# A change to a kernel

A Trainium2 kernel in raw Bass. Each change is traced through the code before it is run; then its result is given, and at the end why.

## The inputs

From the reference program:

~~~python
kernel_name = 'mk_adj_ffn_d1_adj_r2_c0cf47'
_drawn_inputs = setup_inputs
def setup_inputs(seed: int=0):
    np.random.seed(seed)
    _w = jnp.asarray
    def _rec_inputs():
        import jax
        import jax.numpy as jnp
        _gk = jax.random.key(seed)
        x = 7.22e-05 + 1 * jax.random.normal(jax.random.fold_in(_gk, 1), (64, 128, 512), jnp.float32)
        _a = jax.random.bernoulli(jax.random.fold_in(_gk, 2), 0.125, (64, 128, 128))
        _a = jnp.logical_or(_a, jnp.swapaxes(_a, -1, -2))
        _a = jnp.logical_or(_a, jnp.eye(128, dtype=bool))
        _af = _a.astype(jnp.float32)
        _af = _af * jax.random.uniform(jax.random.fold_in(_gk, 3), (64, 128, 128), jnp.float32, 0.05, 4.42607)
        adj = _af
        return (x, adj)
    x, adj = _rec_inputs()
    def _L0_gnn_setup():
        import jax, jax.numpy as jnp
        import numpy as np
        NUM_HEADS = 16
        key = jax.random.key(seed)
        ks = jax.random.split(key, 7)
        B, N, D = (16, 256, 512)
        return {'x': jax.random.normal(ks[0], (B, N, D), dtype=jnp.float32), 'spatial_encoding': jax.random.normal(ks[1], (B, N, N), dtype=jnp.float32), 'edge_encoding': jax.random.normal(ks[2], (B, N, N), dtype=jnp.float32), 'Wq': jax.random.normal(ks[3], (D, D), dtype=jnp.float32) * D ** (-0.5), 'Wk': jax.random.normal(ks[4], (D, D), dtype=jnp.float32) * D ** (-0.5), 'Wv': jax.random.normal(ks[5], (D, D), dtype=jnp.float32) * D ** (-0.5), 'Wo': jax.random.normal(ks[6], (D, D), dtype=jnp.float32) * D ** (-0.5)}
    _L0_gnn_all = _L0_gnn_setup()
    _L0_gnn_in = {k: v for k, v in _L0_gnn_all.items() if k in ('Wq', 'Wk', 'Wv', 'Wo')}
    del _L0_gnn_all
    def _L0_ffn_setup():
        import jax, jax.numpy as jnp
        import numpy as np
        B, S, D, E, K = (4, 1024, 512, 8, 2)
        EPS, W_THRES, TEMP = (0.0001, 0.1, 1.0)
        key = jax.random.key(seed)
        k1, k2, k3, k4, k5 = jax.random.split(key, 5)
        x = jax.random.normal(k1, (B, S, D), dtype=jnp.float32)
        gate_W = jax.random.normal(k2, (D, E), dtype=jnp.float32) * 0.02
        gate_b = jnp.zeros((E,), dtype=jnp.float32)
        expert_W = jax.random.normal(k3, (E, D, D), dtype=jnp.float32) * 0.02
        expert_b = jnp.zeros((E, D), dtype=jnp.float32)
        return {'x': x, 'gate_W': gate_W, 'gate_b': gate_b, 'expert_W': expert_W, 'expert_b': expert_b}
    _L0_ffn_all = _L0_ffn_setup()
    _L0_ffn_in = {k: v for k, v in _L0_ffn_all.items() if k in ('gate_W', 'gate_b', 'expert_W', 'expert_b')}
    del _L0_ffn_all
    return {'x': x, 'adj': adj, 'L0_gnn_Wq': _L0_gnn_in['Wq'], 'L0_gnn_Wk': _L0_gnn_in['Wk'], 'L0_gnn_Wv': _L0_gnn_in['Wv'], 'L0_gnn_Wo': _L0_gnn_in['Wo'], 'L0_ffn_gate_W': _L0_ffn_in['gate_W'], 'L0_ffn_gate_b': _L0_ffn_in['gate_b'], 'L0_ffn_expert_W': _L0_ffn_in['expert_W'], 'L0_ffn_expert_b': _L0_ffn_in['expert_b']}
def setup_inputs(seed=0):
    import zlib
    import numpy as np
    out = dict(_drawn_inputs(seed))
    spreads = {'L0_ffn_gate_b': (0.0, 0.1), 'L0_ffn_expert_b': (0.0, 0.1)}
    factors = {}
    for name, (base, spread) in spreads.items():
        noise = np.random.default_rng([zlib.crc32(name.encode()), seed]).standard_normal(out[name].shape)
        drawn = base * np.exp(spread * noise) if base else spread * noise
        out[name] = jnp.asarray(drawn.astype(out[name].dtype))
    for name, factor in factors.items():
        out[name] = (out[name] * factor).astype(out[name].dtype)
    return out
~~~

## The kernel

This version passes the check below. Parts that the changes do not touch are left out, as marked.

~~~python
import numpy as np
import concourse.bass as bass
from concourse import mybir
from contextlib import ExitStack
P = 128
B = 64
D = 512
DC = D // P
H = 16
HD = D // H
HC = P // HD
E = 8
K = 2
SCALE = float(D) ** -0.5
LN_EPS = 1e-5
GATE_EPS = 1e-4
W_THRES = 0.1
BIG = 3e38
# ... lines 19 to 26 left out
C_ID, C_SEL, C_REV, C_BASE, C_ROW, C_TRI = 0, P, P + E, P + E + 2 * E, P + 2 * E + 2 * E, P + 4 * E + 1
# ... lines 28 to 32 left out
C_ALL = C_DUM + E
class Item:
    def __init__(self, g, per, off, n):
        self.g, self.per, self.off, self.n = g, per, off, n
# ... lines 37 to 47 left out
def build(nc, x, adj, WqT, WkT, WvT, WoT, gate_W, gate_b, expert_W, expert_b, consts, out):
# ... lines 49 to 53 left out
    with top:
        def sb(stack, name, shape, dt=f32):
            return stack.enter_context(nc.sbuf_tensor(name, shape, dt))
        def pb(stack, name, shape, dt=f32):
            return stack.enter_context(nc.psum_tensor(name, shape, dt))
        def sem(name):
            return top.enter_context(nc.semaphore(name))
        def sems(name, n):
            return [sem(f"{name}{i}") for i in range(n)]
        const = sb(top, "const", [P, C_ALL])
        ident = const[:, C_ID:C_ID + P]
# ... lines 65 to 72 left out
        const_in, ident_in = sem("const_in"), sem("ident_in")
# ... lines 74 to 76 left out
def phase_a(nc, v):
    f32, f32r, bf16, i32 = v["f32"], v["f32r"], v["bf16"], v["i32"]
    ALU, ACT, AX = v["ALU"], v["ACT"], v["AX"]
    sem, sems = v["sem"], v["sems"]
    const, ident, fill, ends, zero_tile, tab = v["const"], v["ident"], v["fill"], v["ends"], v["zero_tile"], v["tab"]
    const_in, ident_in, fill_done = v["const_in"], v["ident_in"], v["fill_done"]
# ... lines 83 to 85 left out
    with mem:
        def sb(name, shape, dt=f32):
            return v["sb"](mem, name, shape, dt)
# ... lines 89 to 106 stand in the diff
        half = sb("half", [P, 2])
        xin = sb("xin", [P, 4, D])
        xres = sb("xres", [P, 2, D])
        bias = sb("bias", [P, 4, P])
        prob = sb("prob", [P, 2, DC, HC, P])
        nmax, amax, rsum, rinv = (sb(n, [P, 2, H]) for n in ("nmax", "amax", "rsum", "rinv"))
        oT = sb("oT", [P, DC, P])
# ... lines 114 to 125 stand in the diff
        m1, m2, kmax, den, e2 = (sb(n, [P, 2]) for n in ("m1", "m2", "kmax", "den", "e2"))
        wgt = sb("wgt", [P, K, 2])
# ... lines 128 to 134 left out
        ps_s = [pb("ps_s0"), pb("ps_s1")]
        ps_t = pb("ps_t")
        ps_o = pb("ps_o")
# ... lines 138 to 146 stand in the diff
        x_in, bias_in = sems("x_in", 4), sems("bias_in", 4)
        xres_in, x1_out = sems("xres_in", 2), sems("x1_out", 2)
        kd_out, qd_out = sem("kd_out"), sem("qd_out")
        qs_in, ks_in = sems("qs_in", 2), sems("ks_in", 2)
        spare_out, padded, tab_step = sem("spare_out"), sem("padded"), sem("tab_step")
        bias_done = sem("bias_done")
# ... lines 153 to 159 stand in the diff
        s_full, s_read, absmax_done, exp_done = sem("s_full"), sem("s_read"), sem("absmax_done"), sem("exp_done")
# ... lines 161 to 168 stand in the diff
        raw_in, we_hi_done, we_lo_done, ebias_in = sems("raw_in", E), sem("we_hi_done"), sem("we_lo_done"), sem("ebias_in")
        pool_held = sem("pool_held")
        dve_held, sp_held = sem("dve_held"), sem("sp_held")
        FIRST, LAST = -6, B + 7
        ok = lambda b: 0 <= b < B
        okp = lambda p: 0 <= p < B // 2
        def big(t, c):
            p = t // 2
            if t < 3 and t % 2:
                c = {0: 1, 1: 3}.get(c, 0) if t < 0 else {1: 1, 2: 3}.get(c, 0)
            kind, n, part = ([("Q", p + 1, 0), ("Q", p + 1, 1), ("V", p + 1, 0), ("V", p + 1, 1)],
                             [("O", t - 3, 0), ("K", p + 2, 0), ("O", t - 2, 0), ("K", p + 2, 1)])[t % 2][c]
            return (kind, n, part) if (ok(n) if kind == "O" else okp(n)) else None
# ... lines 182 to 196 stand in the diff
            while s >= 4 * FIRST:
                if unit := of(s // 4, s % 4):
                    return unit
                s -= every
            return None
# ... lines 202 to 204 left out
        def stage(n):
            return vv[:, :, :] if n == "v" else prob[:, 1 if n == "q" else 0].rearrange("p c h m -> p c (h m)")
        HALF = [slice(0, D // 2), slice(D // 2, D)]
        SPLITS = {"k": 2, "q": 1, "v": 1, "o": 1}
# ... lines 209 to 215 stand in the diff
        block = mem.enter_context(nc.Block())
        @block.sync
        def _(sp):
            def hold(semaphore, value):
                sp.wait_ge(semaphore, value)
                sp.sem_inc(sp_held, 1)
# ... lines 222 to 261 left out
            def adjacency_in(b):
                if b >= 4:
                    hold(s_read, 4 * (b - 4) + 4)
                sp.dma_start(bias[:, b % 4, :], adj[b]).then_inc(bias_in[b % 4], 16)
            rows_in(0)
            rows_in(1)
            sp.dma_start(const[:, C_ID:C_ID + P], v["consts"][:, C_ID:C_ID + P]).then_inc(ident_in, 16)
            for i, o in enumerate(HALF):
                sp.dma_start(stage("k")[:, :, o], wide["k"][:, :, o]).then_inc(stage_in["k"][i], 16)
            sp.dma_start(const[:, P:C_ALL], v["consts"][:, P:C_ALL]).then_inc(const_in, 16)
            rows_in(2)
# ... lines 273 to 280 stand in the diff
            hold(w_lo_done["k"], SPLITS["k"])
            sp.dma_start(stage("o"), wide["o"]).then_inc(stage_in["o"][0], 16)
# ... lines 283 to 345 left out
        def _(pe):
            mm = nc.tensor.matmul
            def three(out_, lhs_hi, lhs_lo, rhs_hi, rhs_lo, first, last):
                mm(out_, lhs_hi, rhs_hi, start=first, stop=False)
                mm(out_, lhs_hi, rhs_lo, start=False, stop=False)
                return mm(out_, lhs_lo, rhs_hi, start=False, stop=last)
            def wait_bank(before):
                if before:
                    pe.wait_ge(*emptied(before))
            def transposes(t, c):
# ... lines 356 to 375 stand in the diff
                    return
                kind, n, part = unit
                bank, r = ps_p[c % 2], n % 2
# ... lines 379 to 396 stand in the diff
                        pe.wait_ge(xT_lo_done, 2 * n + 2)
                    w = kind.lower()
                    if n == 0:
                        pe.wait_ge(w_lo_done[w], part + 1 if kind == "K" else SPLITS[w])
                    wait_bank(before_in(big, 2, t, c))
                    for oc in range(2):
                        o = P * (2 * part + oc)
                        for i in range(DC):
                            last = three(bank[:, 2 * P * oc:2 * P * oc + 2 * P], w_hi[w][:, i, o:o + P], w_lo[w][:, i, o:o + P],
                                         xT_hi[:, r, i, :], xT_lo[:, r, i, :], i == 0, i == DC - 1)
                    last.then_inc(K_full if kind == "K" else Q_full, 1)
            def scores(b, c):
                n, r = DC * b + c, b % 2
                if c == 0:
                    pe.wait_ge(ks_in[r], STACK * (b // 2 + 1))
                    pe.wait_ge(qs_in[r], STACK * (b // 2 + 1))
                if n >= 2:
                    pe.wait_ge(s_read, n - 1)
                for h in range(HC):
                    last = mm(ps_s[c % 2][:, P * h:P * h + P], qs[:, r, h, c, :], ks[:, r, h, c, :], start=True, stop=True)
                last.then_inc(s_full, 1)
            def transpose_probs(b, c):
                n = DC * b + c
# ... lines 420 to 422 left out
                for h in range(HC):
                    last = nc.tensor.transpose(ps_t[:, P * h:P * h + P], prob[:, b % 2, c, h, :], ident)
                last.then_inc(pT_full, 1)
            def times_v(b, c):
                n = DC * b + c
                pe.wait_ge(pT_done, n + 1)
                if c == 0:
# ... lines 430 to 476 stand in the diff
        @block.scalar
        def _(act):
            def matrix_hi(n, part=0):
# ... lines 480 to 489 stand in the diff
                    act.dma_start(x_lists[at:at + P, D:W], spare_end[:, i, :]).then_inc(spare_out, 16)
                act.dma_start(out[T + P * i:T + P * i + P, :], zero_tile[:, 0:D]).then_inc(spare_out, 16)
            def halves(tile, part, bank):
                return (tile[:, :, 2 * part:2 * part + 2, :].rearrange("p g c t -> p c g t"),
                        bank[:, :].rearrange("p (c g t) -> p c g t", c=2, g=2))
            def read_projection(t, c):
                unit = big(t, c)
                if not unit or unit[0] == "O":
                    return
                kind, n, part = unit
                bank = ps_p[c % 2]
                if kind == "K":
# ... lines 502 to 504 left out
                    to, of = halves(kT_hi, part, bank)
                    nc.scalar.activation(to, of, ACT.Copy).then_inc(k_hi_done, 1)
                elif kind == "Q":
                    act.wait_ge(Q_full, 2 * n + part + 1)
                    if n >= 1:
                        act.wait_ge(qd_out, 32 * n)
                    to, of = halves(qT_hi, part, bank)
# ... lines 512 to 535 stand in the diff
                if b >= 2 and c == 0:
                    act.wait_ge(rinv_step, 4 * (b - 2) + 4)
                for h in range(HC):
                    i = HC * c + h
                    last = nc.scalar.activation(prob[:, r, c, h, :], prob[:, r, c, h, :], ACT.Exp, bias=nmax[:, r, i:i + 1],
                                                scale=-1.0, accum_out=rsum[:, r, i:i + 1])
                last.then_inc(exp_done, 1)
# ... lines 543 to 552 left out
            for t in range(FIRST, LAST + 1):
                for c in range(DC):
# ... lines 555 to 579 left out
                    if ok(t):
                        if t == 0 and c == 0:
                            act.wait_ge(w_lo_done["q"], SPLITS["q"])
                            act.wait_ge(w_lo_done["o"], SPLITS["o"])
                        exponentials(t, c)
# ... lines 585 to 597 stand in the diff
                    if t == -4 and c == 3:
# ... lines 599 to 606 stand in the diff
                        e = HI_AT.index((t, c))
                        act.wait_ge(raw_in[e], 16)
                        nc.scalar.activation(expert(e, 0), expert(e, 1).bitcast(f32), ACT.Copy).then_inc(we_hi_done, 1)
# ... lines 610 to 613 left out
                act.dma_start(x_lists[bass.ds(end, P), :], zero_tile[:, :]).then_inc(padded, 16)
# ... lines 615 to 631 stand in the diff
                o = HALF[part] if SPLITS[n] == 2 else slice(0, D)
                tt(w_lo[n][:, :, o], stage(n)[:, :, o], w_hi[n][:, :, o].bitcast(f32), ALU.subtract).then_inc(w_lo_done[n], 1)
            def hold(semaphore, value):
                dve.wait_ge(semaphore, value)
                dve.sem_inc(dve_held, 1)
            def low_part(t, c):
                unit = big(t, c)
                if not unit or unit[0] not in "KQ":
                    return
                kind, n, part = unit
                lo, hi, hi_done, done = (kT_lo, kT_hi, k_hi_done, k_lo_done) if kind == "K" else (qT_lo, qT_hi, q_hi_done, q_lo_done)
                of = ps_p[c % 2][:, :].rearrange("p (c g t) -> p c g t", c=2, g=2)
                dve.wait_ge(hi_done, 2 * n + part + 1)
                for g in range(2):
# ... lines 646 to 648 left out
                    else:
                        last = nc.vector.scalar_tensor_tensor(out=to, in0=of[:, :, g, :], scalar=SCALE, in1=less.bitcast(f32),
                                                              op0=ALU.mult, op1=ALU.subtract)
                last.then_inc(done, 1)
            def low_part_of_x(t, c):
                unit = small(t, c)
                if not unit or unit[0] != "X":
                    return
                _, n, part = unit
                of = lambda w: w[:, n % 2, 2 * part:2 * part + 2, :].rearrange("p c t -> p (c t)")
                dve.wait_ge(xT_hi_done, 2 * n + part + 1)
                tt(of(xT_lo), ps_m[:, :], of(xT_hi).bitcast(f32), ALU.subtract).then_inc(xT_lo_done, 1)
            def attention_max(b, c):
                n, r = DC * b + c, b % 2
                if c == 0:
# ... lines 664 to 669 stand in the diff
                for h in range(HC):
                    i = HC * c + h
                    last = nc.vector.tensor_tensor_reduce(out=prob[:, r, c, h, :], in0=ps_s[c % 2][:, P * h:P * h + P], in1=bias[:, b % 4, :],
                                                          scale=-1.0, scalar=BIG, op0=ALU.add, op1=ALU.min, accum_out=nmax[:, r, i:i + 1])
                last.then_inc(s_read, 1)
# ... lines 675 to 683 left out
            def inverse_sums(b, half):
                r, heads = b % 2, slice(H // 2 * half, H // 2 * half + H // 2)
                dve.wait_ge(exp_done, DC * b + 2 * half + 2)
# ... lines 687 to 689 left out
                dve.wait_ge(rinv_step, 4 * b + 2 * half + 1)
                nc.vector.scalar_tensor_tensor(out=rinv[:, r, heads], in0=amax[:, r, heads], scalar=0.0, in1=rinv[:, r, heads],
                                               op0=ALU.not_equal, op1=ALU.mult).then_inc(rinv_step, 1)
            def residual(b):
# ... lines 694 to 700 stand in the diff
                nc.vector.bn_aggr(mv2[:, k, :], st2[:, k, :]).then_inc(mean2, 1)
            wide = lambda w: w[:, :].unsqueeze(2).to_broadcast([P, 2, E])
            rev = const[:, C_REV:C_REV + 2 * E].rearrange("p (a e) -> p a e", a=2)
            def gate_scores(p):
                step = [0]
                def link(ins):
# ... lines 707 to 719 stand in the diff
                    dve.wait_ge(route_step, ROUTE * p + step[0])
                link(tt(eq[:, :, :], score[:, :, :], wide(m1), ALU.is_equal))
                link(tt(key[:, :, :], eq[:, :, :], rev, ALU.mult))
                link(nc.vector.tensor_reduce(kmax[:, :], key[:, :, :], axis=AX.X, op=ALU.max))
# ... lines 724 to 727 left out
                link(tt(key[:, :, :], eq[:, :, :], rev, ALU.mult))
                link(nc.vector.tensor_reduce(kmax[:, :], key[:, :, :], axis=AX.X, op=ALU.max))
                link(tt(mask[:, 1], key[:, :, :], wide(kmax), ALU.is_equal))
                if p >= 1:
# ... lines 732 to 738 stand in the diff
                    dve.wait_ge(route_step, ROUTE * p + step[0])
                dve.wait_ge(gexp_done, p + 1)
                nc.vector.tensor_reduce(den[:, :], eexp[:, :, :], axis=AX.X, op=ALU.add)
                link(tt(em[:, :, :], eexp[:, :, :], mask[:, 1], ALU.mult))
# ... lines 743 to 759 left out
                def link(ins):
                    step[0] += 1
                    ins.then_inc(place_step, 1)
                    dve.wait_ge(place_step, PLACE * p + step[0])
# ... lines 764 to 782 left out
            for t in range(FIRST, LAST + 1):
                odd = t % 2
                for c in range(DC):
# ... lines 786 to 806 left out
                    if t == -2 and c == 0:
# ... lines 808 to 813 stand in the diff
                    if not odd and okp(p):
                        if c == 1:
                            weigh(p)
                        if c == 2:
                            find_places(p)
                    p = (t - 5) // 2
                    if odd and okp(p):
                        if c == 2:
# ... lines 822 to 834 left out
            step = [0]
            def link(ins):
                step[0] += 1
                ins.then_inc(tab_step, 1)
                dve.wait_ge(tab_step, step[0])
# ... lines 840 to 862 left out
        def _(pool):
            tt, ts = nc.gpsimd.tensor_tensor, nc.gpsimd.tensor_scalar
            pool.memset(half[:, :], -0.5).then_inc(half_done, 1)
            pool.wait_ge(half_done, 1)
# ... lines 867 to 899 stand in the diff
                for q in (2 * half, 2 * half + 1):
                    tt(prob[:, r, q], prob[:, r, q], rinv[:, r, HC * q:HC * q + HC].unsqueeze(2).to_broadcast([P, HC, P]), ALU.mult)\
                        .then_inc(prob_done, 1)
            def scatter(p, a):
                r = p % 2
# ... lines 905 to 916 stand in the diff
                    if t == -3 and c == 0:
                        values_lo()
                    if c == 0 and not odd and ok(t - 3):
# ... lines 920 to 946 left out
def phase_b(nc, v):
    f32, f32r, i32 = v["f32"], v["f32r"], v["i32"]
    ALU, ACT, AX = v["ALU"], v["ACT"], v["AX"]
    sem, sems = v["sem"], v["sems"]
    const, ident, fill, ends, zero_tile, tab = v["const"], v["ident"], v["fill"], v["ends"], v["zero_tile"], v["tab"]
    x_lists, out = v["x_lists"], v["out"]
    R = RING
    N = 2 * R
    mem = ExitStack()
    with mem:
        def sb(name, shape, dt=f32):
            return v["sb"](mem, name, shape, dt)
# ... lines 959 to 1051 left out
            def hold(semaphore, value):
                pool.wait_ge(semaphore, value)
                pool.sem_inc(poolb_held, 1)
# ... lines 1055 to 1112 left out
~~~

## The check

Each version is built for the chip and then run in the instruction-level simulator with its race detector on. The run must end, and the outputs must be finite and agree with the reference within bounds. A version can fail by a data race, a semaphore race, a deadlock, NaN or inf, wrong values, a read of memory that it has not written, or a refusal by the build. The simulator fills memory that was never written with NaN and refuses most reads of bytes that still belong to an earlier tile.

## Change 1, to the kernel above

~~~diff
--- before.py
+++ after.py
@@ -89,18 +89,23 @@
         def pb(name):
             return v["pb"](mem, name, [P, 512], f32)
         w_hi, w_lo = {}, {}
+        cols = {"k": D, "q": D, "v": D + E, "o": D + E}
         for n in "kqv":
-            w_hi[n], w_lo[n] = sb(f"w{n}_hi", [P, DC, D], f32r), sb(f"w{n}_lo", [P, DC, D], f32r)
+            w_hi[n], w_lo[n] = sb(f"w{n}_hi", [P, DC, cols[n]], f32r), sb(f"w{n}_lo", [P, DC, cols[n]], f32r)
         xT_hi = sb("xT_hi", [P, 2, DC, 2 * P], f32r)
         xT_lo = sb("xT_lo", [P, 2, DC, 2 * P], f32r)
         kT_hi, kT_lo = sb("kT_hi", [P, 2, DC, P], f32r), sb("kT_lo", [P, 2, DC, P], f32r)
         qT_hi, qT_lo = sb("qT_hi", [P, 2, DC, P], f32r), sb("qT_lo", [P, 2, DC, P], f32r)
         qs = sb("qs", [3 * HD, 2, HC, DC, P], f32r)
         ks = sb("ks", [3 * HD, 2, HC, DC, P], f32r)
-        w_hi["o"], w_lo["o"] = sb("wo_hi", [P, DC, D], f32r), sb("wo_lo", [P, DC, D], f32r)
+        w_hi["o"], w_lo["o"] = sb("wo_hi", [P, DC, cols["o"]], f32r), sb("wo_lo", [P, DC, cols["o"]], f32r)
         vv = sb("vv", [P, 4, D])
         pT = sb("pT", [P, DC, HC, P])
-        gate_w = sb("gate_w", [P, DC, HD])
+        gate_w = sb("gate_w", [P, DC, E])
+        gate_sum = sb("gate_sum", [P, E])
+        gate_x = sb("gate_x", [P, 8, E])
+        gate_x1 = sb("gate_x1", [P, 4, E])
+        all_one = sb("all_one", [P, P])
         gate_bias = sb("gate_bias", [P, E])
         tri = sb("tri", [P, P], bf16)
         ones = sb("ones", [P, P], bf16)
@@ -114,12 +119,11 @@
         oT_hi = sb("oT_hi", [P, DC, P], f32r)
         oT_lo = sb("oT_lo", [P, DC, P], f32r)
         xn2 = sb("xn2", [P, 4, W])
-        xn2T = sb("xn2T", [P, DC, 2 * P])
         st1, st2 = sb("st1", [P, 4, 6]), sb("st2", [P, 4, 6])
         mv1, mv2 = sb("mv1", [P, 4, 2]), sb("mv2", [P, 4, 2])
-        var1, nwt1, rstd1, nmu1, off1 = (sb(n, [P, 4]) for n in ("var1", "nwt1", "rstd1", "nmu1", "off1"))
-        var2, nwt2, rstd2, nmu2, off2 = (sb(n, [P, 4]) for n in ("var2", "nwt2", "rstd2", "nmu2", "off2"))
-        gT = sb("gT", [P, 2 * P])
+        var1, nwt1, rstd1, off1 = (sb(n, [P, 4]) for n in ("var1", "nwt1", "rstd1", "off1"))
+        nmu1, sdev1 = sb("nmu1", [P, 12]), sb("sdev1", [P, 8])
+        var2, nwt2, rstd2, nmu2, off2, shift2 = (sb(n, [P, 4]) for n in ("var2", "nwt2", "rstd2", "nmu2", "off2", "shift2"))
         score, dlt, eexp, eq, key, score2, em = (sb(n, [P, 2, E]) for n in ("score", "dlt", "eexp", "eq", "key", "score2", "em"))
         mask = sb("mask", [P, K, 2, E])
         mask_sum = sb("mask_sum", [P, 3, E], bf16)
@@ -138,9 +142,14 @@
         ps_p = [pb("ps_p0"), pb("ps_p1")]
         ps_m = pb("ps_m")
         ps_g = pb("ps_g")
-        G_T, G_S, G_P = ps_g[:, 0:2 * P], ps_g[:, 2 * P:2 * P + 2 * E], ps_g[:, 3 * P:3 * P + 3 * E]
+        LEFT, RIGHT, WIDE = slice(0, D // 2), slice(D // 2, D), slice(D // 2, D + E)
+        G_V, G_P = ps_g[:, 0:D // 2 + E], ps_g[:, 3 * P:3 * P + 3 * E]
+        G_O = ps_m[:, 0:D // 2 + E]
+        O_W, O_S = ps_o[:, 0:DC * E], ps_o[:, DC * E:DC * E + E]
         stage_in = {n: sems(f"stage_in_{n}", 2 if n == "k" else 1) for n in "kqvo"}
-        small_in = sem("small_in")
+        small_in, gate_in = sem("small_in"), sem("gate_in")
+        wt_full, wt_read, sum_done, gate_sum_done = sem("wt_full"), sem("wt_read"), sem("sum_done"), sem("gate_sum_done")
+        wg_full = sem("wg_full")
         w_hi_done = {n: sem(f"w{n}_hi_done") for n in "kqvo"}
         w_lo_done = {n: sem(f"w{n}_lo_done") for n in "kqvo"}
         zeroed, consts_done = sem("zeroed"), sem("consts_done")
@@ -153,7 +162,7 @@
         stats1, mean1, rstd1_step, xn_done = sem("stats1"), sem("mean1"), sem("rstd1_step"), sem("xn_done")
         stats2, mean2, rstd2_step, xn2_done = sem("stats2"), sem("mean2"), sem("rstd2_step"), sem("xn2_done")
         K_full, Q_full, V_full, O_full = sem("K_full"), sem("Q_full"), sem("V_full"), sem("O_full")
-        X_full, X2_full = sem("X_full"), sem("X2_full")
+        X_full = sem("X_full")
         xT_hi_done, xT_lo_done = sem("xT_hi_done"), sem("xT_lo_done")
         k_hi_done, k_lo_done, q_hi_done, q_lo_done = sem("k_hi_done"), sem("k_lo_done"), sem("q_hi_done"), sem("q_lo_done")
         v_done = sem("v_done")
@@ -161,8 +170,7 @@
         rinv_step, prob_done = sem("rinv_step"), sem("prob_done")
         pT_full, pT_done, pv_done = sem("pT_full"), sem("pT_done"), sem("pv_done")
         oT_done, oT_hi_done, oT_lo_done = sem("oT_done"), sem("oT_hi_done"), sem("oT_lo_done")
-        x1_done, xn2T_done = sem("x1_done"), sem("xn2T_done")
-        gate_full, gT_done, gsum_full, gexp_done = sem("gate_full"), sem("gT_done"), sem("gsum_full"), sem("gexp_done")
+        x1_done, gexp_done = sem("x1_done"), sem("gexp_done")
         route_step, place_full, place_step = sem("route_step"), sem("place_full"), sem("place_step")
         scattered = sems("scattered", 4)
         half_done = sem("half_done")
@@ -182,15 +190,14 @@
         def small(t, c):
             if t % 2 == 0 and c % 2:
                 return ("X", t // 2 + 2, c // 2) if okp(t // 2 + 2) else None
-            if t % 2 == 0 and c % 2 == 0:
-                return ("X2", t - 4 + c // 2, 0) if ok(t - 4 + c // 2) else None
             return None
+        def beside(t, c):
+            unit = big(t, c)
+            return unit if unit and unit[0] == "O" else small(t, c)
         def emptied(unit):
             kind, n, part = unit
             if kind == "O":
                 return x1_done, n + 1
-            if kind == "X2":
-                return xn2T_done, n + 1
             return {"K": k_lo_done, "Q": q_lo_done, "V": v_done, "X": xT_lo_done}[kind], 2 * n + part + 1
         def before_in(of, every, t, c):
             s = 4 * t + c - every
@@ -209,7 +216,7 @@
         def expert(e, part):
             at = (2 * e + part) * DC * D
             return v["we"][:, at:at + DC * D]
-        RSTD, ROUTE, PLACE = 8, 24, 4
+        RSTD, ROUTE, PLACE = 9, 25, 4
         STACK = 16 * 3
         HI_AT = [(B - 2, 1), (B - 2, 2), (B - 1, 1), (B - 1, 2), (B, 2), (B + 1, 3), (B + 3, 0), (B + 3, 1)]
         LO_AT = {0: (B, 0), 1: (B, 2), 2: (B + 1, 0), 3: (B + 2, 0), 4: (B + 2, 2), 5: (B + 3, 0)}
@@ -273,8 +280,7 @@
             rows_in(3)
             sp.dma_start(stage("q"), wide["q"]).then_inc(stage_in["q"][0], 16)
             sp.dma_start(stage("v"), wide["v"]).then_inc(stage_in["v"][0], 16)
-            sp.wait_ge(zeroed, 1)
-            sp.dma_start(gate_w[:, :, 0:E], v["gate_W"].rearrange("(c p) e -> p c e", p=P)).then_inc(small_in, 16)
+            sp.dma_start(gate_w[:, :, :], v["gate_W"].rearrange("(c p) e -> p c e", p=P)).then_inc(gate_in, 16)
             sp.dma_start(gate_bias[:, :], v["gate_b"].rearrange("(a e) -> a e", a=1).to_broadcast([P, E])).then_inc(small_in, 16)
             adjacency_in(0)
             adjacency_in(1)
@@ -356,20 +362,13 @@
                 unit = small(t, c)
                 if not unit:
                     return
-                kind, n, part = unit
-                if kind == "X":
-                    pe.wait_ge(xn_done, 2 * n + 2)
-                else:
-                    pe.wait_ge(xn2_done, n + 1)
-                wait_bank(before_in(small, 1, t, c))
+                _, n, part = unit
+                pe.wait_ge(xn_done, 2 * n + 2)
+                wait_bank(before_in(beside, 1, t, c))
                 for i in range(DC):
-                    if kind == "X":
-                        cc, r = 2 * part + i // 2, i % 2
-                        in_ = xin[:, 2 * (n % 2) + r, P * cc:P * cc + P]
-                    else:
-                        in_ = xn2[:, n % 4, P * i:P * i + P]
-                    last = nc.tensor.transpose(ps_m[:, P * i:P * i + P], in_, ident)
-                last.then_inc(X_full if kind == "X" else X2_full, 1)
+                    cc, r = 2 * part + i // 2, i % 2
+                    last = nc.tensor.transpose(ps_m[:, P * i:P * i + P], xin[:, 2 * (n % 2) + r, P * cc:P * cc + P], ident)
+                last.then_inc(X_full, 1)
             def project(t, c):
                 unit = big(t, c)
                 if not unit:
@@ -379,18 +378,25 @@
                 if kind == "O":
                     pe.wait_ge(oT_lo_done, n + 1)
                     if n == 0:
-                        pe.wait_ge(w_lo_done["o"], SPLITS["o"])
+                        pe.wait_ge(w_lo_done["o"], SPLITS["o"] + 1)
                     wait_bank(before_in(big, 2, t, c))
                     for i in range(DC):
-                        last = three(bank[:, :], oT_hi[:, i, :], oT_lo[:, i, :], w_hi["o"][:, i, :], w_lo["o"][:, i, :], i == 0, i == DC - 1)
+                        three(bank[:, LEFT], oT_hi[:, i, :], oT_lo[:, i, :], w_hi["o"][:, i, LEFT], w_lo["o"][:, i, LEFT], i == 0, i == DC - 1)
+                    wait_bank(before_in(beside, 1, t, c))
+                    for i in range(DC):
+                        last = three(G_O, oT_hi[:, i, :], oT_lo[:, i, :], w_hi["o"][:, i, WIDE], w_lo["o"][:, i, WIDE], i == 0, i == DC - 1)
                     last.then_inc(O_full, 1)
                 elif kind == "V":
                     if n == 0:
-                        pe.wait_ge(w_lo_done["v"], SPLITS["v"])
+                        pe.wait_ge(w_lo_done["v"], SPLITS["v"] + 1)
                     wait_bank(before_in(big, 2, t, c))
                     own = slice(P * part, P * part + P)
                     for i in range(DC):
-                        last = three(bank[:, :], xT_hi[:, r, i, own], xT_lo[:, r, i, own], w_hi["v"][:, i, :], w_lo["v"][:, i, :], i == 0, i == DC - 1)
+                        three(bank[:, LEFT], xT_hi[:, r, i, own], xT_lo[:, r, i, own], w_hi["v"][:, i, LEFT], w_lo["v"][:, i, LEFT], i == 0, i == DC - 1)
+                    if 2 * n + part:
+                        pe.wait_ge(v_done, 2 * n + part)
+                    for i in range(DC):
+                        last = three(G_V, xT_hi[:, r, i, own], xT_lo[:, r, i, own], w_hi["v"][:, i, WIDE], w_lo["v"][:, i, WIDE], i == 0, i == DC - 1)
                     last.then_inc(V_full, 1)
                 else:
                     if kind == "K":
@@ -430,47 +436,51 @@
                     pe.wait_ge(v_done, b + 1)
                     if b >= 1:
                         pe.wait_ge(oT_done, b)
+                    else:
+                        pe.wait_ge(w_lo_done["o"], SPLITS["o"] + 1)
+                        pe.wait_ge(gate_sum_done, 1)
                 for h in range(HC):
                     last = mm(ps_o[HD * h:HD * h + HD, P * c:P * c + P], vv[:, b % 4, HD * (HC * c + h):HD * (HC * c + h) + HD],
                               pT[:, c, h, :], start=True, stop=True)
                 last.then_inc(pv_done, 1)
-            def gate(p):
-                pe.wait_ge(xn2T_done, 2 * p + 2)
-                if p == 0:
-                    pe.wait_ge(small_in, 32)
-                else:
-                    pe.wait_ge(place_step, PLACE * (p - 1) + 1)
-                for cc in range(DC):
-                    last = mm(ps_g[HD * cc:HD * cc + HD, 0:2 * P], gate_w[:, cc, :], xn2T[:, cc, :], start=True, stop=True)
-                last.then_inc(gate_full, 1)
+            turned = [ps_t, ps_o, ps_g, ps_s[1]]
+            def turn_wo():
+                pe.wait_ge(stage_in["o"][0], 16)
+                pe.wait_ge(v_done, 2)
+                for o in range(DC):
+                    for i in range(DC):
+                        last = nc.tensor.transpose(turned[o][:, P * i:P * i + P], stage("o")[:, i, P * o:P * o + P], ident)
+                    last.then_inc(wt_full, 1)
+            def wo_times_gate():
+                pe.wait_ge(wt_read, 2)
+                pe.wait_ge(consts_done, 4)
+                for i in range(DC):
+                    for o in range(DC):
+                        mm(O_W[:, E * i:E * i + E], pT[:, o, i, :], gate_w[:, o, :], start=o == 0, stop=o == DC - 1)
+                for o in range(DC):
+                    last = mm(O_S, all_one[:, :], gate_w[:, o, :], start=o == 0, stop=o == DC - 1)
+                last.then_inc(wg_full, 1)
             pe.wait_ge(ident_in, 16)
             for t in range(FIRST, LAST + 1):
                 for c in range(DC):
                     if ok(t):
                         scores(t, c)
-                    p = (t - 5) // 2
-                    if c == 0 and t % 2 and okp(p):
-                        gate(p)
                     if c == 0 and ok(t - 2):
                         for q in range(DC):
                             times_v(t - 2, q)
                     if ok(t - 1):
                         transpose_probs(t - 1, c)
                     transposes(t, c)
+                    if (t, c) == (-1, 2):
+                        turn_wo()
                     project(t, c)
-                    p = (t - 5) // 2
-                    if c == 1 and t % 2 and okp(p):
-                        pe.wait_ge(gT_done, p + 1)
-                        if p == 0:
-                            pe.wait_ge(const_in, 16)
-                        for r in range(2):
-                            last = mm(G_S[:, E * r:E * r + E], gT[:, P * r:P * r + P], const[:, C_SEL:C_SEL + E], start=True, stop=True)
-                        last.then_inc(gsum_full, 1)
+                    if (t, c) == (0, 1):
+                        wo_times_gate()
                     p = (t - 6) // 2
                     if c == 1 and t % 2 == 0 and okp(p):
-                        pe.wait_ge(route_step, ROUTE * p + 15)
-                        if p == 0:
-                            pe.wait_ge(consts_done, 3)
+                        pe.wait_ge(route_step, ROUTE * p + 16)
+                        if p >= 1:
+                            pe.wait_ge(place_step, PLACE * (p - 1) + 1)
                         mm(G_P, tri[:, :], mask_sum[:, :, :].rearrange("p a e -> p (a e)"), start=True, stop=False)
                         mm(G_P[:, E:3 * E], ones[:, :], mask_sum[:, 0:2, :].rearrange("p a e -> p (a e)"), start=False, stop=False)
                         mm(G_P[:, 2 * E:3 * E], ones[:, :], mask_sum[:, 0, :], start=False, stop=True).then_inc(place_full, 1)
@@ -480,10 +490,12 @@
                 act.wait_ge(stage_in[n][part], 16)
                 o = HALF[part] if SPLITS[n] == 2 else slice(0, D)
                 nc.scalar.activation(w_hi[n][:, :, o], stage(n)[:, :, o], ACT.Copy).then_inc(w_hi_done[n], 1)
+            def gate_hi(n, of):
+                nc.scalar.activation(w_hi[n][:, :, D:D + E], of, ACT.Copy).then_inc(w_hi_done[n], 1)
             def rows_for_nobody(i):
                 if i == 0:
-                    act.wait_ge(zeroed, 2)
-                    act.wait_ge(consts_done, 6)
+                    act.wait_ge(zeroed, 1)
+                    act.wait_ge(consts_done, 7)
                 if i < E - 1:
                     at = E * LIST + P * i
                     act.dma_start(x_lists[at:at + P, 0:D], zero_tile[:, 0:D]).then_inc(spare_out, 16)
@@ -512,24 +524,23 @@
                     nc.scalar.activation(to, of, ACT.Copy, scale=SCALE).then_inc(q_hi_done, 1)
                 else:
                     act.wait_ge(V_full, 2 * n + part + 1)
-                    if n >= 2:
-                        act.wait_ge(pv_done, DC * (2 * (n - 2) + part) + DC)
-                    nc.scalar.activation(vv[:, 2 * (n % 2) + part, :], bank[:, :], ACT.Copy).then_inc(v_done, 1)
+                    b = 2 * n + part
+                    if b >= 4:
+                        act.wait_ge(pv_done, DC * (b - 4) + DC)
+                    nc.scalar.activation(vv[:, b % 4, LEFT], bank[:, LEFT], ACT.Copy)
+                    nc.scalar.activation(vv[:, b % 4, RIGHT], G_V[:, LEFT], ACT.Copy)
+                    if b >= 8:
+                        act.wait_ge(x1_done, b - 7)
+                    nc.scalar.activation(gate_x[:, b % 8, :], G_V[:, D // 2:D // 2 + E], ACT.Copy, scale=sdev1[:, b % 8:b % 8 + 1]).then_inc(v_done, 1)
             def read_transposes(t, c):
                 unit = small(t, c)
                 if not unit:
                     return
-                kind, n, part = unit
-                if kind == "X":
-                    act.wait_ge(X_full, 2 * n + part + 1)
-                    if n >= 2:
-                        act.wait_ge(V_full, 2 * (n - 2) + 2)
-                    nc.scalar.activation(xT_hi[:, n % 2, 2 * part:2 * part + 2, :].rearrange("p c t -> p (c t)"), ps_m[:, :], ACT.Copy).then_inc(xT_hi_done, 1)
-                else:
-                    act.wait_ge(X2_full, n + 1)
-                    if n >= 2:
-                        act.wait_ge(gate_full, n // 2)
-                    nc.scalar.activation(xn2T[:, :, P * (n % 2):P * (n % 2) + P], ps_m[:, :].rearrange("p (c t) -> p c t", c=DC), ACT.Copy).then_inc(xn2T_done, 1)
+                _, n, part = unit
+                act.wait_ge(X_full, 2 * n + part + 1)
+                if n >= 2:
+                    act.wait_ge(V_full, 2 * (n - 2) + 2)
+                nc.scalar.activation(xT_hi[:, n % 2, 2 * part:2 * part + 2, :].rearrange("p c t -> p (c t)"), ps_m[:, :], ACT.Copy).then_inc(xT_hi_done, 1)
             def exponentials(b, c):
                 n, r = DC * b + c, b % 2
                 act.wait_ge(absmax_done, n + 1)
@@ -585,13 +596,8 @@
                     if odd_turn(t) and c >= 2 and ok(t + 3 + c):
                         first_norm(t + 3 + c)
                     p = (t - 5) // 2
-                    if c == 0 and t % 2 and okp(p):
-                        act.wait_ge(gate_full, p + 1)
-                        if p >= 1:
-                            act.wait_ge(gsum_full, p)
-                        nc.scalar.activation(gT[:, :], G_T, ACT.Copy).then_inc(gT_done, 1)
                     if c == 3 and t % 2 and okp(p):
-                        act.wait_ge(route_step, ROUTE * p + 4)
+                        act.wait_ge(route_step, ROUTE * p + 5)
                         nc.scalar.activation(eexp[:, :, :], dlt[:, :, :], ACT.Exp).then_inc(gexp_done, 1)
                     if t == -4 and c == 1:
                         matrix_hi("k", 0)
@@ -599,8 +605,18 @@
                         matrix_hi("k", 1)
                         matrix_hi("q")
                         matrix_hi("v")
+                        act.wait_ge(gate_in, 16)
+                        gate_hi("v", gate_w[:, :, :])
                     if t == -2 and c == 1:
                         matrix_hi("o")
+                    if t == -1 and c == 3:
+                        for o, bank in ((0, ps_t), (2, ps_g)):
+                            act.wait_ge(wt_full, o + 1)
+                            last = nc.scalar.activation(pT[:, o].rearrange("p h t -> p (h t)"), bank[:, :], ACT.Copy)
+                        last.then_inc(wt_read, 1)
+                    if t == 0 and c == 2:
+                        act.wait_ge(wg_full, 1)
+                        gate_hi("o", O_W.rearrange("p (c e) -> p c e", c=DC))
                     if c == 1 and t % 4 == 3 and 0 <= (t - 7) // 4 < E:
                         rows_for_nobody((t - 7) // 4)
                     if (t, c) in HI_AT:
@@ -615,17 +631,17 @@
         @block.vector
         def _(dve):
             tt, ts = nc.vector.tensor_tensor, nc.vector.tensor_scalar
-            nc.vector.memset(gate_w[:, :, :], 0.0).then_inc(zeroed, 1)
             nc.vector.memset(zero_tile[:, :], 0.0).then_inc(zeroed, 1)
             nc.vector.memset(mask_sum[:, :, :], 0.0).then_inc(consts_done, 1)
             nc.vector.memset(ones[:, :], 1.0).then_inc(consts_done, 1)
+            nc.vector.memset(all_one[:, :], 1.0).then_inc(consts_done, 1)
             def constants_out():
                 dve.wait_ge(const_in, 16)
                 nc.vector.tensor_copy(tri[:, :], const[:, C_TRI:C_TRI + P]).then_inc(consts_done, 1)
                 nc.vector.tensor_copy(fill[:, 0, :], const[:, C_BASE:C_BASE + E]).then_inc(consts_done, 1)
                 nc.vector.memset(spare_end[:, :, 1:1 + E], 0.0).then_inc(consts_done, 1)
                 nc.vector.tensor_copy(spare_end[:, :, 0], const[:, C_DUM + 1:C_DUM + E]).then_inc(consts_done, 1)
-                dve.wait_ge(zeroed, 2)
+                dve.wait_ge(zeroed, 1)
                 nc.vector.tensor_copy(zero_tile[:, D:D + 1], const[:, C_DUM:C_DUM + 1]).then_inc(consts_done, 1)
             def matrix_lo(n, part=0):
                 dve.wait_ge(w_hi_done[n], part + 1)
@@ -664,6 +680,7 @@
                     dve.wait_ge(bias_done, b + 1)
                     if b == 0:
                         dve.wait_ge(w_lo_done["o"], SPLITS["o"])
+                        dve.wait_ge(wt_full, DC)
                 if b >= 2:
                     dve.wait_ge(pT_full, n - 2 * DC + 1)
                 hold(s_full, n + 1)
@@ -694,7 +711,9 @@
                 r, k = b % 2, b % 4
                 dve.wait_ge(O_full, b + 1)
                 dve.wait_ge(xres_in[r], 16 * (b // 2) + 16)
-                tt(xres[:, r, :], ps_p[0][:, :], xres[:, r, :], ALU.add).then_inc(x1_done, 1)
+                tt(xres[:, r, LEFT], ps_p[0][:, LEFT], xres[:, r, LEFT], ALU.add)
+                tt(xres[:, r, RIGHT], G_O[:, LEFT], xres[:, r, RIGHT], ALU.add)
+                tt(gate_x1[:, k, :], G_O[:, D // 2:D // 2 + E], gate_x[:, b % 8, :], ALU.add).then_inc(x1_done, 1)
                 dve.wait_ge(x1_done, b + 1)
                 nc.vector.bn_stats(st2[:, k, :], xres[:, r, :]).then_inc(stats2, 1)
                 hold(stats2, b + 1)
@@ -707,13 +726,24 @@
                     step[0] += 1
                     ins.then_inc(route_step, 1)
                     dve.wait_ge(route_step, ROUTE * p + step[0])
-                dve.wait_ge(gsum_full, p + 1)
-                link(tt(score[:, :, :], G_S.rearrange("p (a e) -> p a e", a=2), gate_bias[:, :].unsqueeze(1).to_broadcast([P, 2, E]), ALU.add))
+                dve.wait_ge(rstd2_step, RSTD * (2 * p + 1) + RSTD)
+                if p == 0:
+                    dve.wait_ge(gate_sum_done, 1)
+                    dve.wait_ge(small_in, 16)
+                k = 2 * (p % 2)
+                for r in range(2):
+                    last = nc.vector.scalar_tensor_tensor(out=score[:, r, :], in0=gate_sum[:, :], scalar=shift2[:, k + r:k + r + 1],
+                                                          in1=gate_x1[:, k + r, :], op0=ALU.mult, op1=ALU.add)
+                link(last)
+                for r in range(2):
+                    last = nc.vector.scalar_tensor_tensor(out=score[:, r, :], in0=score[:, r, :], scalar=rstd2[:, k + r:k + r + 1],
+                                                          in1=gate_bias[:, :], op0=ALU.mult, op1=ALU.add)
+                link(last)
                 link(ts(score[:, :, :], score[:, :, :], GATE_EPS, None, ALU.max))
                 link(nc.vector.tensor_reduce(m1[:, :], score[:, :, :], axis=AX.X, op=ALU.max))
                 link(tt(dlt[:, :, :], score[:, :, :], wide(m1), ALU.subtract))
             def choose(p):
-                step = [4]
+                step = [5]
                 def link(ins):
                     step[0] += 1
                     ins.then_inc(route_step, 1)
@@ -732,7 +762,7 @@
                     dve.wait_ge(place_full, p)
                 link(tt(mask_sum[:, 0:2, :], mask[:, 0], mask[:, 1], ALU.add))
             def weigh(p):
-                step = [15]
+                step = [16]
                 def link(ins):
                     step[0] += 1
                     ins.then_inc(route_step, 1)
@@ -808,6 +838,16 @@
                         constants_out()
                     if t == -1 and c == 0:
                         matrix_lo("o")
+                    if t == -1 and c == 3:
+                        for o, bank in ((1, ps_o), (3, ps_s[1])):
+                            dve.wait_ge(wt_full, o + 1)
+                            last = nc.vector.tensor_copy(pT[:, o].rearrange("p h t -> p (h t)"), bank[:, :])
+                        last.then_inc(wt_read, 1)
+                    if t == 0 and c == 3:
+                        dve.wait_ge(w_hi_done["o"], 2)
+                        tt(w_lo["o"][:, :, D:D + E], O_W.rearrange("p (c e) -> p c e", c=DC), w_hi["o"][:, :, D:D + E].bitcast(f32),
+                           ALU.subtract).then_inc(w_lo_done["o"], 1)
+                        nc.vector.tensor_copy(gate_sum[:, :], O_S).then_inc(gate_sum_done, 1)
                     if not odd and c >= 2 and ok(t + 4 + c):
                         first_stats(t + 4 + c)
                     p = (t - 6) // 2
@@ -867,33 +907,55 @@
             def hold(semaphore, value):
                 pool.wait_ge(semaphore, value)
                 pool.sem_inc(pool_held, 1)
-            def rstd(step_sem, base, var, nwt, out_, nmu, off, mean_in, var_in, n):
-                ops = [lambda: ts(var, var_in, LN_EPS, None, ALU.add),
-                       lambda: tt(out_, var, half[:, 0:n], ALU.pow),
-                       lambda: tt(nwt, var, out_, ALU.mult),
-                       lambda: tt(nwt, nwt, out_, ALU.mult),
-                       lambda: ts(nwt, nwt, -0.5, 1.5, ALU.mult, ALU.add),
-                       lambda: tt(out_, out_, nwt, ALU.mult),
-                       lambda: tt(off, nmu, out_, ALU.mult)]
-                ts(nmu, mean_in, -1.0, 0.0, ALU.mult, ALU.add).then_inc(step_sem, 1)
-                for i, op in enumerate(ops):
-                    op().then_inc(step_sem, 1)
-                    if i < len(ops) - 1:
-                        hold(step_sem, base + i + 2)
             def second_rstd(b):
                 k = b % 4
                 hold(mean2, b + 1)
                 if b >= 4:
                     hold(xn2_done, b - 3)
+                    hold(route_step, ROUTE * ((b - 4) // 2) + 2)
                 own = slice(k, k + 1)
-                rstd(rstd2_step, RSTD * b, var2[:, own], nwt2[:, own], rstd2[:, own], nmu2[:, own], off2[:, own], mv2[:, k, 0:1], mv2[:, k, 1:2], 1)
+                var, nwt, out_, nmu = var2[:, own], nwt2[:, own], rstd2[:, own], nmu2[:, own]
+                step = [0]
+                def link(ins):
+                    step[0] += 1
+                    ins.then_inc(rstd2_step, 1)
+                    hold(rstd2_step, RSTD * b + step[0])
+                ts(nmu, mv2[:, k, 0:1], -1.0, 0.0, ALU.mult, ALU.add).then_inc(rstd2_step, 1)
+                step[0] += 1
+                link(ts(var, mv2[:, k, 1:2], LN_EPS, None, ALU.add))
+                tt(shift2[:, own], nmu, nmu1[:, b % 12:b % 12 + 1], ALU.subtract).then_inc(rstd2_step, 1)
+                step[0] += 1
+                link(tt(out_, var, half[:, 0:1], ALU.pow))
+                link(tt(nwt, var, out_, ALU.mult))
+                link(tt(nwt, nwt, out_, ALU.mult))
+                link(ts(nwt, nwt, -0.5, 1.5, ALU.mult, ALU.add))
+                link(tt(out_, out_, nwt, ALU.mult))
+                tt(off2[:, own], nmu, out_, ALU.mult).then_inc(rstd2_step, 1)
             def first_rstd(p):
                 k = 2 * (p % 2)
                 hold(mean1, 2 * p + 2)
                 if p >= 2:
                     hold(xn_done, 2 * p - 2)
+                if p >= 4:
+                    hold(v_done, 2 * p - 6)
                 own = slice(k, k + 2)
-                rstd(rstd1_step, RSTD * p, var1[:, own], nwt1[:, own], rstd1[:, own], nmu1[:, own], off1[:, own], mv1[:, own, 0], mv1[:, own, 1], 2)
+                var, nwt, out_ = var1[:, own], nwt1[:, own], rstd1[:, own]
+                nmu, sdev = nmu1[:, 2 * p % 12:2 * p % 12 + 2], sdev1[:, 2 * p % 8:2 * p % 8 + 2]
+                step = [0]
+                def link(ins):
+                    step[0] += 1
+                    ins.then_inc(rstd1_step, 1)
+                    hold(rstd1_step, RSTD * p + step[0])
+                ts(nmu, mv1[:, own, 0], -1.0, 0.0, ALU.mult, ALU.add).then_inc(rstd1_step, 1)
+                step[0] += 1
+                link(ts(var, mv1[:, own, 1], LN_EPS, None, ALU.add))
+                link(tt(out_, var, half[:, 0:2], ALU.pow))
+                link(tt(nwt, var, out_, ALU.mult))
+                link(tt(nwt, nwt, out_, ALU.mult))
+                link(ts(nwt, nwt, -0.5, 1.5, ALU.mult, ALU.add))
+                link(tt(out_, out_, nwt, ALU.mult))
+                tt(off1[:, own], nmu, out_, ALU.mult).then_inc(rstd1_step, 1)
+                tt(sdev, var, out_, ALU.mult).then_inc(rstd1_step, 1)
             def normalise(b, half):
                 r = b % 2
                 hold(rinv_step, 4 * b + 2 * half + 2)
@@ -905,12 +967,15 @@
                 if a == 0:
                     hold(place_step, PLACE * p + PLACE)
                     hold(route_step, ROUTE * p + ROUTE)
+                hold(xn2_done, 2 * p + a + 1)
                 for k in range(K):
                     pool.indirect_dma_start(out=x_lists, out_offset=bass.IndirectOffsetOnAxis(ap=pos[:, r, k, a:a + 1], axis=0),
                                             in_=xn2[:, 2 * r + a, :], in_offset=None).then_inc(scattered[2 * r + a], 16)
             def values_lo():
                 hold(w_hi_done["v"], 1)
-                tt(w_lo["v"][:, :, :], stage("v"), w_hi["v"][:, :, :].bitcast(f32), ALU.subtract).then_inc(w_lo_done["v"], 1)
+                tt(w_lo["v"][:, :, 0:D], stage("v"), w_hi["v"][:, :, 0:D].bitcast(f32), ALU.subtract).then_inc(w_lo_done["v"], 1)
+                hold(w_hi_done["v"], 2)
+                tt(w_lo["v"][:, :, D:D + E], gate_w[:, :, :], w_hi["v"][:, :, D:D + E].bitcast(f32), ALU.subtract).then_inc(w_lo_done["v"], 1)
             for t in range(FIRST, LAST + 1):
                 odd = t % 2
                 for c in range(DC):
~~~

### Trace

1. The hunks, in order.
   - Buffers: v/o weights widen to D+E=520 columns. gate_w becomes [P,DC,E]. gate_sum, gate_x (8 slots), gate_x1 (4) and all_one are new. xn2T and gT go. nmu1 is [P,12], sdev1 [P,8], shift2 is new.
   - PSUM views: G_V = ps_g[0:264], G_P = ps_g[384:408], G_O = ps_m[0:264], O_W/O_S = ps_o[0:40].
   - Semaphores: gate_in, wt_full, wt_read, sum_done, gate_sum_done, wg_full.
   - `small` loses X2; `beside` adds O units on ps_m. RSTD=9, ROUTE=25.
   - SP: the gate_w load drops its `zeroed` wait.
   - PE: O and V split over two banks; turn_wo and wo_times_gate are new; gate and gsum are removed.
   - ACT: gate_hi, the vv halves, gate_x, the pT copies.
   - DVE: memsets, attention_max wait, residual, gate_scores, pT copies, w_lo["o"] gate columns.
   - Pool: rstd bodies, scatter wait, values_lo.

2. Space. Per partition, in bytes: weights add 4 tensors × 4×8×4 = 512. gate_w shrinks 512→128 (−384). gate_sum 32, gate_x 256, gate_x1 128, all_one 512. xn2T −4096, gT −1024. Net shrinkage.

3. Step counts. First rstd increments: nmu, var, pow, mult, mult, ts, mult, off, sdev = 9. Second: nmu, var, shift, pow, mult, mult, ts, mult, off = 9. `hold(rstd1_step, RSTD*p+step[0])` follows var at 2, pow 3, up to 7 for out_; off and sdev follow unheld, and both need only held values. In second_rstd, after var the hold is 2; shift is 3; pow holds 4. shift reads nmu, covered by the hold at 2. Whether first-norm readers on ACT use RSTD*p+RSTD is in lines left out; RSTD is the shared constant. ROUTE 24→25: gate_scores links 5, choose begins at 5, weigh at 16 where it was 15; the eexp wait 4→5 and the place wait 15→16 agree.

4. Two unlinked operations precede each gate_scores link. r=0 and r=1 write disjoint rows of score; only the last increments. Does the wait on r=1 cover r=0? DVE is a strict FIFO that completes in order, and the previous code had the same shape in `low_part` (`last.then_inc`). Closed. gate_sum, gate_x1 and gate_bias: gate_x1 was written in residual, after which DVE waits `x1_done, b+1`. rstd2_step RSTD*(2p+2) covers shift2 and rstd2.

5. PE order at t=-1. At (−1,2): big(t=-1,c=2): t<3, odd, t<0 → c maps {0:1,1:3}.get(2,0)=0, so unit ("Q",0,0). For c=0: index 1, Q part 1; c=1: index 3, V(0,1); c=2: Q(0,0); c=3: Q(0,0)? The `t < 0` branch gives c=2→0 and c=3→0, index 0 twice. But precedence: `c = {..}.get(c,0) if t<0 else ...`. At t=-1, p=t//2=-1, p+1=0. Mapping 0→1,1→3,2→0,3→0 would omit V part 0 and repeat Q part 0. This is passing code, so it needs resolving: V(0,0) has index 2.

6. Correction to step 5: the dictionary is read again. `{0: 1, 1: 3}.get(c, 0) if t < 0`: t=-1 gives indices 1, 3, 0, 0. With t//2 for t=-1 equal to −1, n=0. V(0,0) would then never be projected, while the passing code waits `v_done, b+1`. The expression may parse otherwise: the chained comparison `t < 3 and t % 2` holds at −1. The dictionary pick must be read with the outer tuple: index `t % 2` = 0 is the Q/V list, so even turns project Q and V, and odd turns O and K. At t=-1: c=0 is K(1,0), c=1 is K(1,1), c=2 and 3 are O(-4), that is None. At t=-2: Q(0,0), Q(0,1), V(0,0), V(0,1). The lists agree with `v_done`.

7. turn_wo at (-1,2) waits `stage_in["o"]` 16 and `v_done` 2, so ACT has emptied G_V for V(0,0) and V(0,1) before ps_g is overwritten. It writes ps_t, ps_o, ps_g, ps_s[1]. gate_w for wo_times_gate has no direct wait; `v_done` 2 follows V, which waits `w_lo_done["v"]` 2, after gate_in. all_one is the third consts_done increment, covered by 4. Ordered.

8. Who may overwrite ps_s[1] before DVE has copied it? DVE at (-1,3): `for o, bank in ((1, ps_o), (3, ps_s[1]))`, then `wt_read`. PE's next use is scores(0,1) at (0,1): `ps_s[c % 2]`, n=1, and `if n >= 2: pe.wait_ge(s_read, n - 1)` does not fire. The `wt_read, 2` wait stands in wo_times_gate, called after `scores` and `project` in (0,1). Between come scores(0,0), whose waits are ks_in and qs_in for pair 0, and project(0,0) = Q(1,0). That waits xT_lo_done 4 and the bank of K(1,0): before_in goes from (-1,2), None, to (-1,0), so k_lo_done 3, which low_part raises in unit (-1,0). DVE raises it from a call whose position is left out, but its unit precedes (-1,3). No printed wait orders the copy before scores(0,1). The remaining chance is an edge hidden in SP's omitted lines.

9. ps_o and ps_t afterwards: wo_times_gate writes ps_o after wt_read 2. times_v(0,0) waits `w_lo_done["o"]` 2 and gate_sum_done. ps_t is next written at t=1, later on PE than the wt_read wait. Stage "o" in prob[:,0]: attention_max(0,0) waits `wt_full, DC`. These close.

10. ps_g in the steady state: G_V (columns 0–263) and G_P (384–407) lie in one 2 KiB bank. Turn t=6: at c=1 PE writes G_P for p=0 after route_step; at c=2 DVE runs find_places(0), which reads the place result; at (6,2) PE projects V(4,0). Its waits are the bank of Q(4,0) at (6,0), q_lo_done 9, and `v_done, 8`. Does either follow DVE's read of G_P? q_lo_done comes from low_part for (6,0), v_done 8 from ACT for V(3,1). `place_step` is waited only before the next G_P. So a TensorE write to G_V may meet a VectorE read of G_P in the same bank and partitions. The Trainium skill's PSUM page states that any such pair collides even at disjoint columns. The read's lines are omitted, but the retained `place_step, PLACE*(p-1)+1` guard marks it. ACT's read of G_V can likewise meet DVE's read of G_P.
   The old gate and G_S users of this bank were chained: gate(p) waited `place_step`; that wait moved to the G_P write alone.

11. The opposite direction, G_P after ACT's G_V read: at (t−1,1) project K waits for the bank of V at (t−2,3), so v_done is met before (t,1). That direction closes.

12. ps_m: O(0) at (3,0) waits, through `beside`, for X at (2,3); O(1) at (3,2) finds O(0) at (3,0) and waits x1_done 1. X at (4,1) finds O(1). Closed.

13. Ring slots: gate_x slot b%8 waits x1_done b−7; sdev1 slot reuse waits v_done 2p−6; nmu1's 12 slots are read by shift2 on Pool, and Pool's later holds on rstd2_step in second_rstd cover that read. rstd2 reuse waits `route_step` for score's second link. The xn2 reader moved to scatter, with `xn2_done`. No deadlock appears: route_step p needs rstd2 of 2p+1, which needs route of two pairs earlier.

14. Two unordered pairs remain, both in PSUM: DVE's copy of ps_s[1] against scores(0,1), and G_V against G_P in ps_g. The first is met early, before any result. The arithmetic otherwise matches: gate columns follow Wo·gate, and shift2, rstd2 and bias are applied after. The forecast is a data race.

Verdict before the run: it fails with a data race (chance of passing: 17 in 100).

### Result

The version failed with a data race.

~~~text
PsumBankConflict: PSUM bank conflict (core 0): PE WRITE(ps_s1) and the earlier DVE READ(ps_s1) both use PSUM bank 1, partitions 0-31, and nothing orders them: the earlier instruction is DVE instruction #43 and engine PE is only synchronized with DVE instructions through #39.
Prior Instruction I-18005 : DVE TensorCopy wait:S[wt_full]>=4 out=[dt.float32@pT_set+1536:[[2048, 128], [1, 512]]] in=[dt.float32@ps_s1_set:[[512, 128], [1, 512]]]  update:S[wt_read]++1
Current Instruction I-2686 :  PE Matmult out=[dt.float32@ps_s1_set:[[512, 128], [1, 128]]] in=[dt.float32r@ks_set+128:[[4096, 96], [1, 128]], dt.float32r@qs_set+128:[[4096, 96], [1, 128]]] start_tensor_calc=True stop_tensor_calc=True tile_size=(128, 128) tile_position=(0, 0) 
~~~

## Trying a fix

Step 8 found this: the message's PE WRITE(ps_s1) is scores(0, 1), and DVE instruction #43 is the ps_s[1] copy raising wt_read, while PE is synchronized only through #39. A wait on wt_read must precede that write. Step 10's ps_g pair needs place_step before G_V.

~~~diff
--- before.py
+++ after.py
@@ -396,4 +396,6 @@
                     if 2 * n + part:
                         pe.wait_ge(v_done, 2 * n + part)
+                    if n >= 4:
+                        pe.wait_ge(place_step, PLACE * (n - 4) + 1)
                     for i in range(DC):
                         last = three(G_V, xT_hi[:, r, i, own], xT_lo[:, r, i, own], w_hi["v"][:, i, WIDE], w_lo["v"][:, i, WIDE], i == 0, i == DC - 1)
@@ -419,4 +421,6 @@
                 if n >= 2:
                     pe.wait_ge(s_read, n - 1)
+                elif n == 1:
+                    pe.wait_ge(wt_read, 2)
                 for h in range(HC):
                     last = mm(ps_s[c % 2][:, P * h:P * h + P], qs[:, r, h, c, :], ks[:, r, h, c, :], start=True, stop=True)
~~~

Both copies raise wt_read once, so 2 orders scores(0, 1) after DVE's read. V(n) runs in turn 2n-2, just after G_P for p = n-4; place_step 4(n-4)+1 likely marks the end of its read, as the guard before the next G_P assumes. The new risk is a cycle if DVE, before find_places, needs a result of that V unit; the printed calls need only earlier units. A pass is likely, though left-out lines may hide another race. Chance of passing: 77 in 100.

The patched version passed the check.

The run confirms that the patched version passes. It tested neither hunk alone, so the `place_step` one is not proven; the patched version was not run on a chip. The `wt_read` hunk cures the reported fault. The try's "Both copies" are four: ACT and DVE make two each, and each engine raises `wt_read` once, with its second copy. Where DVE reads `G_P` stands in left-out lines, so there the try guesses, though the old guard supports it.

## Why change 1 failed

The deciding rule comes from the check's message and the Trainium skill's PSUM page: a TensorE write and a VectorE read of one bank and quadrant must be ordered. The page says that an overlap raises `PSUM_COLLISION` and that colliding readers mostly get wrong data. If the two met on a chip, DVE's copy would be at that risk (not run). Before the change nothing printed used `ps_s[1]` ahead of n = 1, so the unguarded first trip was harmless.

The trace in hindsight. The decisive step is 8, which named the pair and the unfired guard. The result settles its doubt about omitted SP lines: no ordering edge exists there. Its words "That waits xT_lo_done 4" are false, without effect on the verdict: the wait stands under `if kind == "K":`, and the unit is Q(1,0).

Step 5, "so unit ("Q",0,0)", is false: in Python -1 % 2 = 1 selects the O/K list, giving O(-4), hence None. Step 6 corrects it.

Step 4, "Two unlinked operations precede each gate_scores link", is false: in the first two of the five links only the r = 0 operation lacks the increment, and the other three links have no such operation.

Step 10, "`place_step` is waited only before the next G_P", holds for PE alone; Pool's `scatter` and DVE's `link` wait on it too. The pair that the step names rests partly on omitted lines. The failing run stopped before it, and the pass of the patched version, which orders it, does not show that it would have been reported.

Step 11, "project K waits for the bank of V", lacks the trip after the last V: at t = 62 the unit at (61, 1) is K(32, 0), which `okp` rejects. The step names no wait for that trip.

Step 13, "The xn2 reader moved to scatter", is false: `scatter` read `xn2` before the change too. PE's reads of it went away, and the wait on `xn2_done` was added to `scatter`.

To carry over. When a change borrows a PSUM bank for setup work, check that the first ordinary write to that bank is ordered, directly or through other waits, after the setup's readers, especially where a loop's reuse guard skips its first trips.
